# A change to a kernel

A Trainium2 kernel in raw Bass. Each change is traced through the code before it is run; then its result is given, and at the end why.

## The inputs

From the reference program:

~~~python
kernel_name = 'mk_seq_postln_d2_jaxref_r8_3b80ca'
~~~

The reference program's inputs, by name, type and shape:

~~~text
L0_attn_x: float32 [1, 1024, 256]
L0_attn_z: float32 [4, 256, 256]
L0_attn_W_bc: float32 [128, 256]
L0_attn_W_dt: float32 [256, 64]
L0_attn_b_dt: float32 [256]
L0_attn_A_log: float32 [256, 32]
L0_attn_D_param: float32 [256]
L0_ffn_wq_gate: int32 [704, 256]
L0_ffn_s_gate: float32 [704]
L0_ffn_wq_up: int32 [704, 256]
L0_ffn_s_up: float32 [704]
L0_ffn_wq_down: int32 [256, 704]
L0_ffn_s_down: float32 [256]
L1_attn_W_in_states: float32 [512, 256]
L1_attn_W_in_gates: float32 [512, 256]
L1_attn_conv_w: float32 [512, 4]
L1_attn_conv_b: float32 [512]
L1_attn_W_dt: float32 [128, 512]
L1_attn_W_b: float32 [16, 512]
L1_attn_W_c: float32 [16, 512]
L1_attn_W_dtproj: float32 [512, 128]
L1_attn_b_dtproj: float32 [512]
L1_attn_A_log: float32 [512, 16]
L1_attn_D: float32 [512]
L1_attn_W_out: float32 [256, 512]
L1_ffn_ln1_w: float32 [256]
L1_ffn_ln2_w: float32 [256]
L1_ffn_wq: float32 [256, 2048]
L1_ffn_wk: float32 [256, 2048]
L1_ffn_wv: float32 [256, 2048]
L1_ffn_wo: float32 [2048, 256]
L1_ffn_gate_w: float32 [16, 256]
L1_ffn_eg_w: float32 [16, 176, 256]
L1_ffn_eu_w: float32 [16, 176, 256]
L1_ffn_ed_w: float32 [16, 256, 176]
L1_ffn_sg_w: float32 [352, 256]
L1_ffn_su_w: float32 [352, 256]
L1_ffn_sd_w: float32 [256, 352]
~~~

## The kernel

This version passes the check below. Parts that the changes do not touch are left out, as marked.

~~~python
from collections import deque
from contextlib import ExitStack
from dataclasses import dataclass
from functools import partial
import numpy as np
import concourse.bass as bass
from concourse import mybir
ALU = mybir.AluOpType
ACT = mybir.ActivationFunctionType
AX = mybir.AxisListType
F32 = mybir.dt.float32
BF16 = mybir.dt.bfloat16
I32 = mybir.dt.int32
P = 128
TOKENS, DIM = 1024, 256
SIZES = (256, 256, 256, 256)
CHUNKS, LAST = len(SIZES), len(SIZES) - 1
START = [sum(SIZES[:c]) for c in range(CHUNKS)]
T, TB = max(SIZES), max(SIZES) // P
KD = DIM // P
# ... lines 21 to 23 left out
FT = -(-HIDDEN0 // P)
# ... lines 25 to 29 left out
HEADS, HEAD = 16, 128
EXPERTS, TOPK, EXPERT_I, SHARED_I = 16, 6, 176, 352
# ... lines 32 to 36 left out
PARTS = 3
# ... lines 38 to 56 left out
for _name, _n in (("b_dt0", KD), ("A_log0", KD * STATE0), ("D0", KD), ("s_gate", FT), ("s_up", FT),
                  ("s_down", KD), ("conv_w", K1 * TAPS), ("conv_b", K1), ("b_dt1", K1),
# ... lines 59 to 71 left out
    return range(max(kb - START[c] // P, 0), blocks(c))
SCORED = [(c, h, qb) for c in range(CHUNKS) for h in range(HEADS) for qb in range(blocks(c))]
PRODUCTS = [(c, h, j) for c in range(CHUNKS) for h in range(HEADS) for j in range(key_groups(c))]
class Signal:
    def __init__(self, sem, per, step=1):
        self.sem, self.per, self.step = sem, per, step
    def at(self, c, i=-1):
        return (c * self.per + (i if i >= 0 else self.per + i) + 1) * self.step
class Order:
    def __init__(self, sem):
        self.sem, self.count = sem, 0
    def tick(self):
        self.count += 1
        return self.sem, 1
class Stream:
    def __init__(self, engine):
        self.engine, self.passed = engine, {}
    def wait_ge(self, signal, c, i=-1):
        self.wait_value(signal.sem, signal.at(c, i))
    def wait_value(self, sem, value):
        if value > 0 and self.passed.get(id(sem), 0) < value:
            self.passed[id(sem)] = value
            self.engine.wait_ge(sem, value)
class Idle:
# ... lines 96 to 102 stand in the diff
    fetch_head = rms_square = rms_mean = rms_scale = rms_turn = residual = place = make_v = make_qk = nothing
    score = invert = turn = apply = even_out = turn_out = project_out = nothing
    fetch_expert = store = route = route_rank = route_pick = turn_weights = up_gate = up = weigh_up = down = nothing
    finish_sum = finish = nothing
SCORES, WORK, WIDE, ANY = ((0,), (1,)), ((2,), (3,), (4,)), ((0, 1),), ((0,), (1,), (2,), (3,), (4,))
SCANS, WIDE_SCANS = ((5,), (6,), (7,)), ((5, 6),)
@dataclass
class Stage:
    run: partial
    parts: tuple
    after: tuple = ()
    gives: tuple = ()
    bank: tuple = ()
    among: tuple = WORK
    until: tuple = ()
    lag: float = 0.2
# ... lines 119 to 125 stand in the diff
    return "dve", sum(0.155 + 0.00104 * n for n in widths)
def act(*widths):
    return "act", sum(0.16 + 0.00086 * n for n in widths)
def pool(*widths):
    return "pool", sum(0.02 + 0.00245 * n for n in widths)
POOL_POWER = "pool", 0.75
DMA = "sp", 0.3
TABLE = 1.3
class Lane:
    def __init__(self, stages, bonus=0.0, window=12):
        self.stages, self.bonus, self.window = stages, bonus, window
        self.queue, self.over = deque(), False
    def candidates(self):
        while len(self.queue) < self.window and not self.over:
            stage = next(self.stages, "over")
            if stage == "over":
                self.over = True
            elif stage is None:
                break
            else:
                self.queue.append([stage, 0, 0.0])
        blocked = set()
        for entry in self.queue:
            stage, i, _ = entry
# ... lines 150 to 157 left out
class Units:
    def __init__(self, p, reached):
        self.p, self.reached, self.order, self.next = p, reached, [], [(0, 0), (0, 0)]
# ... lines 161 to 163 left out
    def choose(self):
# ... lines 165 to 169 left out
        if some[1] and (("delta", c1, 1 + k1 // STATE1) in self.reached or not some[0]):
            return 1
        return 0 if some[0] else None
    def fetches(self):
        total = CHUNKS * sum(UNITS)
# ... lines 175 to 188 left out
    def each(self):
        for g in range(CHUNKS * sum(UNITS)):
# ... lines 191 to 193 left out
    def decays(self):
        for unit in self.each():
# ... lines 196 to 199 left out
            after = [("delta", c, 0 if layer == 0 else 1 + k // STATE1)]
# ... lines 201 to 207 left out
    def drives(self):
        for unit in self.each():
# ... lines 210 to 213 left out
            after = [("delta", c, 0 if layer == 0 else 1 + k // STATE1), ("rows", g)]
# ... lines 215 to 227 left out
    def weighs(self):
        for unit in self.each():
# ... lines 230 to 234 left out
            if g >= SLOTS:
                b = g - SLOTS
                bc, bl, bk = self.order[b]
                after.append(("add", b + 1 if bc and bk % STATES[bl] == 0 else b))
# ... lines 239 to 249 left out
    def adds(self):
        for unit in self.each():
# ... lines 252 to 257 left out
            if c == 0 and n == 0:
                yield Stage(run, (pe(size, size),), (("weigh", g),), (("add", g),), ("sum", layer, half), SCORES,
                            ("y", 0, layer + half))
            elif c == 0:
                yield Stage(run, (pe(size, size),), (("weigh", g),), (("add", g),))
            elif n:
                after = [("weigh", g)]
                if n == 1 and layer == 0:
                    after.append(("tok", c - 1, 0))
                elif n == 1 and layer == 1 and (half or c > 1):
                    after.append(("y", c, 1) if half else ("y", c - 1, 2))
                yield Stage(run, (pool(PAIR * size),), tuple(after), (("add", g),))
    def skips(self):
        for unit in self.each():
            if unit is None:
                yield None
                continue
            g, c, layer, k = unit
            half, n = divmod(k, STATES[layer])
            if n == STATES[layer] - 1:
                run = partial(self.p.skip1, c, half) if layer else partial(self.p.skip0, c)
                yield Stage(run, (dve(SIZES[c], SIZES[c]),), (("add", g),), (("y", c, layer + half),))
class Chain:
    def __init__(self, p):
        self.p = p
    def lanes(self):
# ... lines 284 to 299 stand in the diff
            size = SIZES[c]
            yield Stage(partial(p.load_x, c), (DMA,), (("y", c - 2, 0),) if c > 1 else (), (("x0", c),), lag=4.0)
            yield Stage(partial(p.dbc, c), (pe(size, size), act(size)), (("x0", c), ("first",)),
                        (("dbc", c), ("rows0", c)), ("dbc", c))
            yield Stage(partial(p.project_dt, c), (pe(size, size),), (("dbc", c),), (("dt", c),), ("dt", c),
                        until=("read", "dt", c))
            yield from self.softplus(c, 0, ("dt", c), ("dt", c))
    def normalize(self, c, j):
        p = self.p
        n = blocks(c)
        yield Stage(partial(p.norm_stats, c, j), (("dve", 0.9 + 0.7 * n), POOL_POWER), (("tok", c, j),),
                    (("rstd", c, j),))
        after = (("out", c - 2),) if j == 2 and c > 1 else ()
        gives = (("x3", c), ("normed", c, j)) if j == 2 else (("normed", c, j),)
        yield Stage(partial(p.norm_scale, c, j), (dve(*[DIM] * n),), (("rstd", c, j), *after), gives,
                    user=("ffn", c) if j == 0 else ())
    def to_channels(self, c, j):
        p = self.p
        gives = (("xT", c, j),) + ((("scratch", "ffn", c),) if j else ())
        yield Stage(partial(p.to_channels, c, j), (pe_turn(2 * blocks(c)), act(2 * SIZES[c])),
                    (("normed", c, j),), gives, ("ch", c, j))
    def between(self, c):
        p = self.p
        size, n = SIZES[c], blocks(c)
# ... lines 324 to 327 left out
        for i in range(FT):
            yield Stage(partial(p.ffn_up, c, i), (pe(*[size] * 4), act(size), dve(size, size)),
                        (("xT", c, 0), ("adjusted", 1)),
                        (("hid", c, i),), ("ffn", c, i))
        yield Stage(partial(p.ffn_down, c), (pe(*[size] * 12), dve(size, size)),
                    (("hid", c, FT - 1), ("adjusted", 2)), (("s", c),), ("down", c))
# ... lines 334 to 347 left out
        yield Stage(partial(p.x_proj, c), (pe(*[size] * 8), act(size, size)),
                    (("conv", c, K1 - 1), ("adjusted", 3)), (("ts", c), ("rows1", c)), ("x", c))
        for g in range(2):
            yield Stage(partial(p.project_delta, c, g), (pe(size, size),), (("ts", c),), (("delta_mm", c, g),),
                        ("delta", c, g), until=("read", "delta", c, g))
            yield from self.softplus(c, 1 + g, ("delta_mm", c, g), ("delta", c, g))
# ... lines 354 to 356 left out
    def behind(self, c):
        p = self.p
        size, n = SIZES[c], blocks(c)
# ... lines 360 to 363 left out
        yield Stage(partial(p.to_tokens, c, 2), (pe_turn(2 * n),), (("s2", c),),
                    (("tok", c, 2), ("scratch", "y", c)), ("tok", c, 2), until=("normed", c, 2))
# ... lines 366 to 373 left out
def load_lane(p):
    for i in range(len(LOADS)):
        yield Stage(partial(p.load, i), (DMA,), (("scan", i + 1),), (("in", i),), lag=6.0)
def chore_lane(p):
    for i, us in enumerate((1.8, 1.0, 1.2, 0.5)):
        yield Stage(partial(p.chore, i), (("dve", us),), (("in", (FFN_LOADS if i < 3 else MAMBA_LOADS) - 1),),
                    (("adjusted", i),))
class Attention:
# ... lines 382 to 388 left out
    def rms(self, c, r, given):
        p, size, n = self.p, SIZES[c], blocks(c)
# ... lines 391 to 393 left out
        yield Stage(partial(p.rms_square, c, r), (act(*[DIM + 200] * n),), (given, *free), (("squared", c, r),),
# ... lines 395 to 420 left out
    def projections(self):
        p = self.p
        for c in range(CHUNKS):
            size, n = SIZES[c], blocks(c)
            for h in range(HEADS):
                given = (("hT", c, 0), ("head_w", c, h), *self.kv_free(c, h))
                yield Stage(partial(p.make_v, c, h), (pe(*[HEAD] * 2 * n), act(size)), given,
                            (("v", c, h), ("v_mm", c, h)), ("v", c, h))
                bc, bh = divmod(c * HEADS + h - 2, HEADS)
                if bc >= 0:
                    given += (("scored", bc, bh),)
                yield Stage(partial(p.make_qk, c, h), (pe(*[size] * 4), act(size, size)), given,
# ... lines 433 to 447 left out
    def products(self):
        p = self.p
        def turn(i):
            c, h, j = PRODUCTS[i]
            pairs = sum(len(queries_of(c, kb)) for kb in group_keys(c, j))
# ... lines 453 to 461 left out
        def apply(i):
            c, h, j = PRODUCTS[i]
            pairs = sum(len(queries_of(c, kb)) for kb in group_keys(c, j))
# ... lines 465 to 554 left out
def weave(p):
# ... lines 556 to 562 left out
    while True:
# ... lines 564 to 611 left out
        if i == len(stage.parts) - 1:
# ... lines 613 to 615 left out
            for event in ends:
                if event not in LOADED:
                    reached[event] = over + stage.lag
                if event[0] == "scratch":
# ... lines 620 to 624 left out
        if ("weigh", CHUNKS * sum(UNITS) - 1) in reached and not scans_over:
# ... lines 626 to 630 left out
        self.bank, self.order, self.users, self.holders = weave(Idle())
# ... lines 632 to 649 left out
def build_program(nc, d, out):
    ctx = ExitStack()
    with ctx:
# ... lines 653 to 658 left out
        def signal(name, per, step=1):
            return Signal(semaphore(name), per, step)
# ... lines 661 to 668 left out
        def bank_of(*use):
            return shared[plan.bank[use]]
# ... lines 671 to 696 left out
        def col(name, i=0, rows=P):
            at, _ = COLS[name]
            return cols[0:rows, at + i:at + i + 1]
        x0s = many("x0T", 2, [P, KD, T])
        dbc = sb("dbcT", [P, T])
        delta0s, delta1 = many("delta0T", 2, [P, KD, T]), sb("delta1T", [P, K1, T])
        w0s, w1 = many("w0T", 2, [P, KD, T]), sb("w1T", [P, K1, T])
        hid = sb("hiddenT", [P, FT, T])
# ... lines 705 to 752 left out
        first_in = semaphore("first_in")
        ffn_in = semaphore("ffn_in")
        mamba_in = semaphore("mamba_in")
        moe_in = semaphore("moe_in")
        FIRST_IN, FFN_IN, MAMBA_IN, MOE_IN = 4 * 16, 3 * 16, 4 * 16, 6 * 16
        zeroed = Signal(semaphore("zeroed"), 5)
        a_raised = Signal(semaphore("a_raised"), 2)
        a_ready = Signal(semaphore("a_ready"), 3)
        halved = Signal(semaphore("halved"), 3)
        adjusted = Signal(semaphore("weights_adjusted"), 4)
        rows_in = [semaphore(f"rows_in{i}") for i in range(len(rows))]
        decayed = semaphore("decayed")
        driven = semaphore("driven")
        scanned = semaphore("scanned")
        weighed = semaphore("weighed")
        carried = semaphore("carried")
        added = semaphore("added")
        summed = semaphore("summed")
        skipped0 = signal("skipped0", KD)
        skipped1 = signal("skipped1", K1)
        x0_in = [Signal(semaphore(f"x0_in{i}"), 1, 16) for i in range(2)]
        dbc_mm = signal("dbc_mm", 1)
        dbc_ready = signal("dbc_ready", 1)
        rows_stored = [signal("rows0_stored", 2, 16), signal("rows1_stored", 2, 16)]
        dt_mm = signal("dt_mm", 1)
# ... lines 778 to 783 stand in the diff
        tok_mm = signal("to_tokens_mm", 3)
        var_ready = signal("var_ready", 3)
        rstd = signal("rstd", 3)
        normed = signal("normed", 3)
        ch_mm = signal("to_channels_mm", 2)
        xT_ready = signal("xT_ready", 2)
        up_mm = signal("ffn_up_mm", FT)
        ffn_tanh = signal("ffn_tanh", FT)
        ffn_gated = signal("ffn_gated", FT)
        hid_ready = signal("hid_ready", FT)
        down_mm = signal("ffn_down_mm", 1)
        ffn_added = signal("ffn_added", 1)
        hs_mm = signal("hs_mm", 2)
        hs_in = signal("hs_in", 2)
        gate_mm = signal("gate_mm", 2)
        gate_tanh = signal("gate_tanh", 2)
        gate_ready = signal("gate_ready", 2)
        conv_done = signal("conv_done", K1)
        conv_tanh = signal("conv_tanh", K1)
        hs_ready = signal("hs_ready", K1)
        pad_ready = signal("pad_ready", K1)
        x_mm = signal("x_proj_mm", 1)
        bc_ready = signal("bc_ready", 1)
        ts_ready = signal("time_step_ready", 1)
# ... lines 808 to 828 left out
        exped = semaphore("exped")
# ... lines 830 to 859 left out
        def wait_unit(e, sem, c, layer, k=-1):
# ... lines 861 to 868 left out
        def wait_slot_free(e, c, layer, k):
            before = plan.unit[c, layer, k] - len(state)
            if before >= 0:
                bc, bl, bk = plan.order[before]
# ... lines 873 to 882 left out
        def sum_of(c, layer, half):
            if c == 0:
                return bank_of("sum", layer, half)[:, 0:PAIR * SIZES[0]].rearrange("p (a b) -> p a b", a=PAIR)
# ... lines 886 to 894 left out
        def wait_scratch(e, *user):
            at = plan.users.index(user)
            if not at:
                return
            kind, *which = plan.users[at - 1]
            if kind == "ffn":
                e.wait_ge(ch_mm, which[0], 1)
            elif kind == "y":
                e.wait_ge(tok_mm, which[0], 2)
            elif kind == "softplus":
                c, g = which
                e.wait_ge(delta_ready[1 if g else 0], c, g - 1 if g else 0)
# ... lines 907 to 917 left out
        def turns(c, h, j):
            return HEADS * sum(key_groups(b) for b in range(c)) + h * key_groups(c) + j + 1
        def moved(c, h, j):
            mine = on_scalar(c, j)
            before = sum(HEADS * sum(on_scalar(b, i) == mine for i in range(key_groups(b))) for b in range(c))
            a_head = sum(on_scalar(c, i) == mine for i in range(key_groups(c)))
            return before + h * a_head + sum(on_scalar(c, i) == mine for i in range(j + 1))
# ... lines 925 to 965 left out
        def by_tile(t, size):
            return t.rearrange("p (a b) -> p a b", b=size)
        class Sync(Idle):
# ... lines 969 to 975 left out
            def load_x(self, c):
# ... lines 977 to 979 left out
            def load(self, i):
# ... lines 981 to 984 left out
                if name in whole:
                    to = whole[name][:, :, :]
                elif name in words:
                    to = words[name][:, :].bitcast(I32)
                else:
                    to = w_dtproj[:, :]
                loaded = ffn_in if i < FFN_LOADS else mamba_in if i < MAMBA_LOADS else moe_in
                self.dma(to, d[name]).then_inc(loaded, 16)
# ... lines 993 to 1039 left out
        class Tensor(Idle):
# ... lines 1041 to 1049 left out
            def take(self, use, signal_, c, n=-1):
                return self.take_bank(plan.bank[use], signal_.sem, signal_.at(c, n))
            def project(self, to, weights, moving):
                instruction = None
                for k, (weight, m) in enumerate(zip(weights, moving)):
                    instruction = self.matmul(to, weight, m, start=k == 0, stop=k == len(weights) - 1)
# ... lines 1056 to 1061 left out
            def add_up(self, g, c, layer, k):
# ... lines 1063 to 1065 left out
                if n == 0:
                    signal_, i = (skipped1, PAIR * half + 1) if layer else (skipped0, KD - 1)
                    self.take(("sum", layer, half), signal_, c, i)
                e.wait_value(weighed, g + 1)
                tiles = slot_of(c, layer, k)
                to = sum_of(c, layer, half)
                for i in range(PAIR):
                    done = self.matmul(to[:, i, :], ident[:, :], tiles[:, i, :], start=n == 0 and i == 0,
                                       stop=n == STATES[layer] - 1, skip_group_check=True)
                done.then_inc(summed, 1)
            def dbc(self, c):
# ... lines 1077 to 1079 left out
                b, x0 = self.take(("dbc", c), dbc_ready, c), x0s[c % 2]
                self.project(b[:, 0:size], [w_bc0[:, k, :] for k in range(KD)],
                             [x0[:, k, 0:size] for k in range(KD)]).then_inc(dbc_mm.sem, 1)
            def project_dt(self, c):
                size = SIZES[c]
                self.e.wait_ge(dbc_ready, c)
                b = self.take(("dt", c), sp_x[0], c)
                for k in range(KD):
                    mm = self.project(b[:, k * size:(k + 1) * size], [w_dt0[:, k * P:(k + 1) * P]],
                                      [dbc[0:RANK0, 0:size]])
                mm.then_inc(dt_mm.sem, 1)
            def to_tokens(self, c, j):
                self.e.wait_ge((skipped0, ffn_added, mamba_added)[j], c)
                b = self.take(("tok", c, j), normed, c, j)
                src = by_tile(s[:, 0:KD * SIZES[c]], SIZES[c]) if j else sum0[:, :, 0:SIZES[c]]
# ... lines 1095 to 1112 left out
            def ffn_down(self, c):
# ... lines 1114 to 1117 left out
                for k in range(KD):
                    mm = self.project(b[:, k * size:(k + 1) * size],
                                      [w_down0[0:n[i], i, k * P:(k + 1) * P] for i in range(FT)],
                                      [hid[0:n[i], i, 0:size] for i in range(FT)])
# ... lines 1122 to 1142 left out
            def project_delta(self, c, g):
                size = SIZES[c]
                self.e.wait_ge(ts_ready, c)
                b = self.take(("delta", c, g), sp_x[1], c, 2 * g + 1)
# ... lines 1147 to 1189 left out
            def score(self, c, h, qb):
# ... lines 1191 to 1196 left out
                sides, to = score_bank(c, h, qb)
# ... lines 1198 to 1200 left out
                for at in range(0, n_keys, BANK):
                    upto = min(at + BANK, n_keys)
                    self.matmul(to[:, at:upto], q[h % 2][:, qb * P:(qb + 1) * P], tile[:, 0, at:upto],
                                start=True, stop=upto < n_keys)
                self.matmul(to[:, n_keys - P:n_keys], ident_b[:, :], mask_b[:, :], start=False,
# ... lines 1206 to 1214 left out
            def apply(self, c, h, j):
# ... lines 1216 to 1221 left out
                b = bank_of("ao", c, h)
# ... lines 1223 to 1254 left out
            def turn_weights(self, c):
                self.e.wait_ge(split_ready, c)
                b = self.take(("weights", c), cw_ready, c)
                to = b[0:PARTS * EXPERTS, 0:SIZES[c] // 2].bitcast(BF16)
                for tb in range(blocks(c)):
                    mm = self.transpose(to[:, tb * P:(tb + 1) * P], cw_b[:, tb, :], ident_b[:, :])
# ... lines 1261 to 1288 left out
            def down(self, c, g):
# ... lines 1290 to 1296 left out
                b = bank_of("acc", c)
# ... lines 1298 to 1306 left out
        class Scalar(Idle):
# ... lines 1308 to 1316 left out
            def decay(self, g, c, layer, k):
                e, size, (half, n) = self.e, SIZES[c], part_of(layer, k)
                e.wait_ge(a_ready, 0, 1)
                e.wait_ge(delta_ready[layer], c, half)
                before = g - len(scan_bank)
                if before >= 0:
                    unit = plan.order[before]
                    if unit in plan.carry_of:
                        e.wait_value(carried, plan.carry_of[unit] + 1)
                    else:
                        e.wait_value(weighed, before + 1)
                to = unit_bank(g, size)
                for i in range(PAIR):
                    kt = PAIR * half + i
                    done = self.activation(to[:, i * size:(i + 1) * size], delta_of(layer, c)[:, kt, 0:size], ACT.Exp,
                                           scale=a_rate[layer][:, kt, n:n + 1])
                done.then_inc(decayed, 1)
            def carry(self, g, c, layer, k):
                if c == LAST:
                    return
                half, n = part_of(layer, k)
                self.e.wait_value(weighed, g + 1)
                states = by_tile(unit_bank(g, SIZES[c]), SIZES[c])
                self.activation(h_end[layer][:, n, PAIR * half:PAIR * (half + 1)], states[:, :, SIZES[c] - 1],
                                ACT.Copy).then_inc(carried, 1)
            def dbc(self, c):
                e, size = self.e, SIZES[c]
                e.wait_ge(dbc_mm, c)
                e.wait_ge(dt_mm, c - 1)
                e.wait_ge(rows_stored[0], c - 1)
                self.activation(dbc[:, 0:size], bank_of("dbc", c)[:, 0:size], ACT.Copy).then_inc(dbc_ready.sem, 1)
                e.wait_ge(dbc_ready, c)
# ... lines 1349 to 1355 stand in the diff
                if layer:
                    e.wait_ge(delta_mm, c, half)
                else:
                    e.wait_ge(dt_mm, c)
                wait_scratch(e, "softplus", c, g)
# ... lines 1361 to 1372 stand in the diff
                e.wait_ge(ch_mm, c, j)
                e.wait_ge((ffn_added, mamba_added)[j], c - 1)
                self.activation(xT[j][:, :, 0:size], by_tile(bank_of("ch", c, j)[:, 0:KD * size], size),
                                ACT.Copy).then_inc(xT_ready.sem, 1)
            def ffn_up(self, c, i):
                e, n, size = self.e, min(P, HIDDEN0 - i * P), SIZES[c]
                e.wait_ge(up_mm, c, i)
                e.wait_ge(halved, 0, 1)
                wait_scratch(e, "ffn", c)
                self.activation(hid[0:n, i, 0:size], bank_of("ffn", c, i)[0:n, 0:size], ACT.Tanh,
                                scale=half_b1[0:n, i:i + 1]).then_inc(ffn_tanh.sem, 1)
            def hs(self, c, g):
                e, size = self.e, SIZES[c]
                e.wait_ge(hs_mm, c, g)
                e.wait_ge(pad_ready, c - 1)
                e.wait_ge(y_gated, c - 1)
                if c == 0:
                    e.wait_ge(zeroed, 0)
                self.activation(pad_hs[:, 2 * g:2 * g + 2, TAPS - 1:TAPS - 1 + size],
                                by_tile(bank_of("hs", c, g)[:, 0:2 * size], size), ACT.Copy).then_inc(hs_in.sem, 1)
            def conv_silu(self, c, kt):
                e, size = self.e, SIZES[c]
                e.wait_ge(pad_ready, c, kt)
                self.activation(gate[:, kt, 0:size], hs[:, kt, 0:size], ACT.Tanh,
                                scale=0.5).then_inc(conv_tanh.sem, 1)
            def x_proj(self, c):
                e, size = self.e, SIZES[c]
                b = bank_of("x", c)
                e.wait_ge(x_mm, c)
                e.wait_ge(rows_stored[1], c - 1)
                self.activation(bc1[:, 0:size], b[0:2 * STATE1, size:2 * size], ACT.Copy).then_inc(bc_ready.sem, 1)
                e.wait_ge(delta_mm, c - 1)
                self.activation(time_step[:, 0:size], b[:, 0:size], ACT.Copy).then_inc(ts_ready.sem, 1)
# ... lines 1406 to 1409 left out
            def gate(self, c, g):
# ... lines 1411 to 1413 left out
                self.activation(gate[:, 2 * g:2 * g + 2, 0:size],
                                by_tile(bank_of("gate", c, g)[:, 0:2 * size], size), ACT.Tanh,
# ... lines 1416 to 1427 left out
            def rms_turn(self, c, r):
# ... lines 1429 to 1435 left out
                b = bank_of("rms", c, r)
                for k in range(KD):
                    done = self.activation(hTs[r][:, k, 0:size], b[:, k * size:(k + 1) * size], ACT.Copy,
                                           scale=col(("ln1", "ln2")[r], k))
                done.then_inc(hT_ready[r].sem, 1)
            def make_v(self, c, h):
# ... lines 1442 to 1444 left out
                self.activation(kv[kv_slot(c, h)][:, 1, START[c]:START[c] + SIZES[c]],
                                bank_of("v", c, h)[:, 0:SIZES[c]], ACT.Copy).then_inc(v_ready.sem, 1)
            def make_qk(self, c, h):
                e, b, size = self.e, bank_of("qk", c, h), SIZES[c]
# ... lines 1449 to 1453 left out
                self.activation(q[h % 2][:, 0:size], b[:, 0:size], ACT.Copy, scale=SCALE).then_inc(q_ready.sem, 1)
                wait_kv_free(e, c, h)
                self.activation(tile[:, 0, START[c]:START[c] + size], b[:, size:2 * size],
                                ACT.Copy).then_inc(k_ready.sem, 1)
# ... lines 1458 to 1466 left out
            def score(self, c, h, qb):
# ... lines 1468 to 1473 left out
                self.activation(probs[probs_at(c, h, qb)][:, 0:n_keys], b[:, 0:n_keys], ACT.Exp,
                                bias=st[:, 0, qb:qb + 1], accum_out=st[:, 1, qb:qb + 1]).then_inc(exped, 1)
            def turn(self, c, h, j):
# ... lines 1477 to 1481 left out
                src, dst = bank_of("turn", c, h, j), pt_of(c, h, j)
                for lo, hi in spans(c, j):
                    done = self.activation(dst[:, lo:hi], src[:, lo:hi], ACT.Copy)
                done.then_inc(pt_scalar, 1)
            def even_out(self, c, h):
                e, b = self.e, bank_of("ao", c, h)
# ... lines 1488 to 1490 left out
                for qb in range(blocks(c)):
                    done = self.activation(ao[h % 2][:, qb, :], b[:, qb * HEAD:(qb + 1) * HEAD], ACT.Copy,
                                           scale=soft[h % len(soft)][:, 2, qb:qb + 1])
                done.then_inc(ao_ready.sem, 1)
            def turn_out(self, c, h):
# ... lines 1496 to 1499 left out
                self.activation(aot[g % len(aot)][:, 0:SIZES[c]], bank_of("out", c, h)[:, 0:SIZES[c]],
                                ACT.Copy).then_inc(aot_ready.sem, 1)
# ... lines 1502 to 1505 left out
            def turn_weights(self, c):
# ... lines 1507 to 1509 left out
                src = bank_of("weights", c)[0:PARTS * EXPERTS, 0:size // 2].bitcast(BF16)
                self.activation(cwT_b[:, 0:size], src, ACT.Copy).then_inc(cw_ready.sem, 1)
            def up_gate(self, c, g):
# ... lines 1513 to 1518 left out
                self.activation(hh[g % len(hh)][:, 0:upto], bank_of("moe_gate", c, g)[:, 0:upto], ACT.Tanh,
                                scale=0.5).then_inc(moe_tanh.sem, 1)
        class Vector(Idle):
            engine = "dve"
            def __init__(self, e, order):
                self.e, self.order = e, order
                self.tt, self.ts = e.engine.tensor_tensor, e.engine.tensor_scalar
                self.stt, self.copy = e.engine.scalar_tensor_tensor, e.engine.tensor_copy
            def settle(self):
                self.e.wait_value(self.order.sem, self.order.count)
            def begin(self):
# ... lines 1530 to 1535 left out
                for i, tile in enumerate((a0, a1)):
                    e.wait_ge(a_raised, 0, i)
                    self.ts(tile[:, :, :], tile[:, :, :], -1.0, None, ALU.mult).then_inc(a_ready.sem, 1)
                e.wait_value(first_in, FIRST_IN)
                at = {name: slice(lo, lo + n) for name, (lo, n) in COLS.items()}
                self.ts(d0_plus1[:, :], cols[:, at["D0"]], 1.0, None, ALU.add).then_inc(a_ready.sem, 1)
                self.ts(half_d1[:, :], cols[:, at["D1"]], 0.5, None, ALU.mult).then_inc(halved.sem, 1)
                self.ts(half_b1[:, :], cols[:, at["s_gate"]], 0.5, None, ALU.mult).then_inc(halved.sem, 1)
                self.stt(gate_up[:, :], cols[:, at["s_gate"]], 0.5, cols[:, at["s_up"]], ALU.mult,
                         ALU.mult).then_inc(halved.sem, 1)
                e.wait_ge(zeroed, 0)
            def chore(self, i):
                e = self.e
                if i < 3:
                    e.wait_value(ffn_in, FFN_IN)
                    weight = (wq_gate, wq_up, wq_down)[i]
                    self.ts(weight[:, :, :].bitcast(F32), weight[:, :, :], -ZERO_POINT, None,
                            ALU.add).then_inc(adjusted.sem, 1)
                elif i == 3:
                    e.wait_value(mamba_in, MAMBA_IN)
                    self.ts(w_x1[:, :, :], w_x1[:, :, :], 0.5, None, ALU.mult).then_inc(adjusted.sem, 1)
            def scan(self, i, g, c, layer, k):
# ... lines 1558 to 1564 left out
                states = unit_bank(g, size)[:, i * size:(i + 1) * size]
                done = e.engine.tensor_tensor_scan(states, states, drive[g % len(drive)][:, i, 0:size],
                                                   h_end[layer][:, n, kt:kt + 1], ALU.mult, ALU.add)
                if i == PAIR - 1:
                    done.then_inc(scanned, 1)
            def weigh(self, g, c, layer, k):
                e, size = self.e, SIZES[c]
                e.wait_value(scanned, g + 1)
                wait_rows(e, g)
                wait_slot_free(e, c, layer, k)
                self.tt(slot_of(c, layer, k), by_tile(unit_bank(g, size), size), rows_of(g, c, 1),
                        ALU.mult).then_inc(weighed, 1)
            def skip0(self, c):
                e, y, size = self.e, sum_of(c, 0, 0), SIZES[c]
                wait_sum(e, c, 0, 0)
                e.wait_ge(a_ready, 0)
                for k in range(KD):
                    self.stt(sum0[:, k, 0:size], x0s[c % 2][:, k, 0:size], d0_plus1[:, k:k + 1], y[:, k, :],
                             ALU.mult, ALU.add).then_inc(skipped0.sem, 1)
            def skip1(self, c, half):
                e, y, size = self.e, sum_of(c, 1, half), SIZES[c]
                wait_sum(e, c, 1, half)
                e.wait_ge(halved, 0, 0)
                for i in range(PAIR):
# ... lines 1589 to 1623 stand in the diff
                    self.stt(to_w, hs[:, 2 * half:2 * half + 2, 0:size], 0.5, to, ALU.mult,
                             ALU.mult).then_inc(w_ready[1].sem, 1)
                else:
                    e.wait_ge(x0_in[c % 2], c // 2)
                    self.tt(to_w, to, x0s[c % 2][:, :, 0:size], ALU.mult).then_inc(w_ready[0].sem, 1)
            def statistics(self, x, st):
                for tb, tokens in enumerate(x):
                    self.e.engine.bn_stats(st[:, tb, 0:6], tokens).then_inc(*self.order.tick())
                self.settle()
                for tb in range(len(x)):
                    self.e.engine.bn_aggr(st[:, tb, 6:8], st[:, tb, 0:6]).then_inc(*self.order.tick())
                self.settle()
                return self.ts(st[:, 0:len(x), 8], st[:, 0:len(x), 7], LN_EPS, None, ALU.add)
            def scaled(self, to, x, st):
                for tb, (t, tokens) in enumerate(zip(to, x)):
                    done = self.ts(t, tokens, st[:, tb, 6:7], st[:, tb, 9:10], ALU.subtract, ALU.mult)
                return done
            def tokens(self, c, j):
                return [bank_of("tok", c, j)[:, tb * DIM:(tb + 1) * DIM] for tb in range(blocks(c))]
            def norm_stats(self, c, j):
                self.e.wait_ge(tok_mm, c, j)
                self.statistics(self.tokens(c, j), stats[(3 * c + j) % 2]).then_inc(var_ready.sem, 1)
            def norm_scale(self, c, j):
                e, st, x = self.e, stats[(3 * c + j) % 2], self.tokens(c, j)
                e.wait_ge(rstd, c, j)
                if j < 2:
                    if j == 0:
                        wait_scratch(e, "ffn", c)
                    to = [xn[:, tb * DIM:(tb + 1) * DIM] for tb in range(blocks(c))]
                else:
                    e.wait_ge(moe_added, c - 2)
                    to = [x3[c % 2][:, tb, :] for tb in range(blocks(c))]
                self.scaled(to, x, st).then_inc(normed.sem, 1)
            def ffn_up(self, c, i):
                e, n, size = self.e, min(P, HIDDEN0 - i * P), SIZES[c]
                b, to = bank_of("ffn", c, i), hid[0:n, i, 0:size]
                e.wait_ge(ffn_tanh, c, i)
                self.stt(to, to, 1.0, b[0:n, 0:size], ALU.add, ALU.mult).then_inc(ffn_gated.sem, 1)
                e.wait_ge(halved, 0)
                e.wait_ge(ffn_gated, c, i)
                self.stt(to, b[0:n, size:2 * size], gate_up[0:n, i:i + 1], to, ALU.mult,
                         ALU.mult).then_inc(hid_ready.sem, 1)
            def ffn_down(self, c):
                e, size, b = self.e, SIZES[c], bank_of("down", c)
                e.wait_ge(down_mm, c)
                e.wait_ge(ch_mm, c, 0)
                for k in range(KD):
                    done = self.stt(s[:, k * size:(k + 1) * size], b[:, k * size:(k + 1) * size], col("s_down", k),
                                    xT[0][:, k, 0:size], ALU.mult, ALU.add)
                done.then_inc(ffn_added.sem, 1)
            def conv_taps(self, c, kt):
# ... lines 1675 to 1677 left out
                self.ts(hs[:, kt, 0:size], pad_hs[:, kt, 0:size], col("conv_w", kt * TAPS), col("conv_b", kt),
                        ALU.mult, ALU.add).then_inc(*self.order.tick())
                for j in range(1, TAPS):
                    self.settle()
                    done = self.stt(hs[:, kt, 0:size], pad_hs[:, kt, j:j + size], col("conv_w", kt * TAPS + j),
                                    hs[:, kt, 0:size], ALU.mult, ALU.add)
                    done.then_inc(*(self.order.tick() if j < TAPS - 1 else (conv_done.sem, 1)))
                e.wait_ge(conv_done, c, kt)
                self.copy(pad_hs[:, kt, 0:TAPS - 1], pad_hs[:, kt, size:size + TAPS - 1]).then_inc(pad_ready.sem, 1)
            def conv_silu(self, c, kt):
                e, size = self.e, SIZES[c]
                e.wait_ge(conv_tanh, c, kt)
                self.stt(hs[:, kt, 0:size], gate[:, kt, 0:size], 1.0, hs[:, kt, 0:size], ALU.add,
                         ALU.mult).then_inc(hs_ready.sem, 1)
            def gate(self, c, g):
                e, size = self.e, SIZES[c]
                to = gate[:, 2 * g:2 * g + 2, 0:size]
                e.wait_ge(gate_tanh, c, g)
                self.stt(to, to, 1.0, by_tile(bank_of("gate", c, g)[:, 0:2 * size], size), ALU.add,
                         ALU.mult).then_inc(gate_ready.sem, 1)
            def gate_y(self, c):
# ... lines 1699 to 1701 left out
                self.stt(hs[:, :, 0:size], gate[:, :, 0:size], 0.5, hs[:, :, 0:size], ALU.mult,
                         ALU.mult).then_inc(y_gated.sem, 1)
            def project_y(self, c):
# ... lines 1705 to 1707 left out
                self.tt(by_tile(s[:, 0:upto], size), by_tile(bank_of("y", c)[:, 0:upto], size),
                        xT[1][:, :, 0:size], ALU.add).then_inc(mamba_added.sem, 1)
            def rms_mean(self, c, r):
                e, st, n = self.e, stats_b[r], blocks(c)
                e.wait_ge(squared[r], c)
                self.ts(st[:, 0:n, 1], st[:, 0:n, 0], 1.0 / DIM, RMS_EPS, ALU.mult, ALU.add).then_inc(mean_sq[r].sem, 1)
            def rms_scale(self, c, r):
                e, st, x, n = self.e, stats_b[r], (x3[c % 2], x4)[r], blocks(c)
                e.wait_ge(rms_ready[r], c)
                for tb in range(n):
                    done = self.ts(hn[:, tb, :], x[:, tb, :], st[:, tb, 2:3], None, ALU.mult)
# ... lines 1719 to 1731 left out
            def turn(self, c, h, j):
# ... lines 1733 to 1737 left out
                src, dst = bank_of("turn", c, h, j), pt_of(c, h, j)
# ... lines 1739 to 1741 left out
            def project_out(self, c, g):
# ... lines 1743 to 1748 left out
                x, b = (x4 if g else x3[c % 2]), bank_of("wo", c, g)
                self.tt(flat(x4[:, 0:n, :]), b[:, 0:n * DIM], flat(x[:, 0:n, :]), ALU.add).then_inc(x4_ready.sem, 1)
# ... lines 1751 to 1756 left out
            def route(self, c):
                e, n = self.e, blocks(c)
                logits = bank_of("route", c)[:, 0:n * EXPERTS].rearrange("p (a b) -> p a b", b=EXPERTS)
# ... lines 1760 to 1762 left out
                e.engine.reduce_max(small[0], logits, AX.X).then_inc(*self.order.tick())
                self.settle()
                self.tt(ex, logits, self.over(c, small[0]), ALU.subtract).then_inc(logits_ready.sem, 1)
            def route_rank(self, c):
                e, tt, n = self.e, self.tt, blocks(c)
# ... lines 1768 to 1771 left out
                total(small[1], ex, AX.X).then_inc(*self.order.tick())
                self.settle()
                e.engine.reciprocal(small[1], small[1]).then_inc(*self.order.tick())
                self.settle()
                tt(prob, ex, self.over(c, small[1]), ALU.mult).then_inc(*self.order.tick())
                mine = prob.unsqueeze(3).to_broadcast(pairs_shape)
                other = prob.unsqueeze(2).to_broadcast(pairs_shape)
                before = (earlier[:, :].rearrange("p (a b) -> p a b", b=EXPERTS).unsqueeze(1)
                          .to_broadcast(pairs_shape))
                above, equal = (t[:, 0:n * EXPERTS * EXPERTS].rearrange("p (a b c) -> p a b c", a=n, c=EXPERTS)
# ... lines 1782 to 1784 left out
                self.settle()
                tt(above, other, mine, ALU.is_gt).then_inc(*self.order.tick())
                tt(equal, other, mine, ALU.is_equal).then_inc(*self.order.tick())
                self.settle()
                tt(equal, equal, before, ALU.mult).then_inc(*self.order.tick())
                self.settle()
                tt(above, above, equal, ALU.add).then_inc(*self.order.tick())
                self.settle()
                total(keep, above, AX.X).then_inc(*self.order.tick())
            def route_pick(self, c):
                e, tt, ts, n = self.e, self.tt, self.ts, blocks(c)
                _, prob, keep, chosen, cw, small = self.routing(c)
                total = e.engine.reduce_sum
                self.settle()
                ts(keep, keep, TOPK - 0.5, None, ALU.is_lt).then_inc(*self.order.tick())
                self.settle()
                tt(chosen, prob, keep, ALU.mult).then_inc(*self.order.tick())
                self.settle()
                total(small[2], chosen, AX.X).then_inc(*self.order.tick())
                self.settle()
                e.engine.reciprocal(small[3], small[2]).then_inc(*self.order.tick())
                self.settle()
                tt(cw, chosen, self.over(c, small[3]), ALU.mult).then_inc(*self.order.tick())
                for part in range(PARTS):
                    here = cw_b[:, 0:n, part * EXPERTS:(part + 1) * EXPERTS]
                    self.settle()
                    if part < PARTS - 1:
                        self.copy(here, cw).then_inc(*self.order.tick())
                        self.settle()
                        tt(cw, cw, here, ALU.subtract).then_inc(*self.order.tick())
                    else:
                        self.copy(here, cw).then_inc(split_ready.sem, 1)
            def up_gate(self, c, g):
                e, upto = self.e, len(GROUPS[g]) * SIZES[c]
                to = hh[g % len(hh)][:, 0:upto]
                e.wait_ge(moe_tanh, c, g)
                self.stt(to, to, 1.0, bank_of("moe_gate", c, g)[:, 0:upto], ALU.add,
                         ALU.mult).then_inc(moe_gated.sem, 1)
            def up(self, c, g):
                e, upto = self.e, len(GROUPS[g]) * SIZES[c]
                to = hh[g % len(hh)][:, 0:upto]
                e.wait_ge(moe_gated, c, g)
                e.wait_ge(moe_up_mm, c, g)
                self.stt(to, bank_of("moe_up", c, g)[:, 0:upto], 0.5, to, ALU.mult, ALU.mult).then_inc(moe_up.sem, 1)
            def weigh_up(self, c, g):
# ... lines 1830 to 1832 left out
                to = hh[g % len(hh)][:, 0:upto]
                e.wait_ge(moe_up, c, g)
                e.wait_ge(weigh_mm, c, g - SHARED_GROUPS)
                self.tt(to, to, bank_of("moe_weigh", c, g)[:, 0:upto], ALU.mult).then_inc(moe_weighed.sem, 1)
            def finish_sum(self, c):
# ... lines 1838 to 1840 left out
                self.tt(flat(x4[:, 0:n, :]), bank_of("acc", c)[:, 0:n * DIM], flat(x3[c % 2][:, 0:n, :]),
                        ALU.add).then_inc(moe_added.sem, 1)
# ... lines 1843 to 1850 left out
        class Pool(Idle):
            engine = "pool"
            def __init__(self, e):
                self.e, self.tt = e, e.engine.tensor_tensor
            def drive(self, g, c, layer, k):
# ... lines 1856 to 1859 left out
                self.tt(drive[g % len(drive)][:, :, 0:size], w_of(layer, c)[:, PAIR * half:PAIR * (half + 1), 0:size],
                        rows_of(g, c, 0), ALU.mult).then_inc(driven, 1)
            def add_up(self, g, c, layer, k):
# ... lines 1863 to 1866 left out
                to = sum_of(c, layer, half)
                if n > 1:
                    e.wait_value(added, plan.add_of[c, layer, k - 1] + 1)
                    so_far = to
# ... lines 1871 to 1878 left out
                self.tt(to, so_far, slot_of(c, layer, k), ALU.add).then_inc(added, 1)
            def to_power(self, st, to, of, n):
                return self.tt(st[:, 0:n, to], st[:, 0:n, of], neg_half[:, 0:n], ALU.pow)
# ... lines 1882 to 1888 left out
            def residual(self, c):
                self.e.wait_ge(x4_ready, c)
                x, n = x3[c % 2], blocks(c)
                self.tt(flat(x[:, 0:n, :]), flat(x[:, 0:n, :]), flat(x4[:, 0:n, :]),
                        ALU.add).then_inc(residual.sem, 1)
# ... lines 1894 to 1897 left out
        vector = Vector(Stream(nc.vector), Order(semaphore("vector_order")))
# ... lines 1899 to 1913 left out
def columns(a):
# ... lines 1915 to 1920 left out
def kernel(**inputs):
# ... lines 1922 to 1924 left out
    per_partition = {
        "b_dt0": a["L0_attn_b_dt"], "A_log0": a["L0_attn_A_log"], "D0": a["L0_attn_D_param"],
        "s_gate": a["L0_ffn_s_gate"], "s_up": a["L0_ffn_s_up"], "s_down": a["L0_ffn_s_down"],
        "conv_w": a["L1_attn_conv_w"], "conv_b": a["L1_attn_conv_b"], "b_dt1": a["L1_attn_b_dtproj"],
# ... lines 1929 to 1948 left out
    arrays = {
        "x0T": tiles_of(a["L0_attn_x"][0].T),
        "cols": np.concatenate([columns(per_partition[n]) for n in COLS], axis=1),
# ... lines 1952 to 1978 left out
~~~

## The check

Each version is built for the chip and then run in the instruction-level simulator with its race detector on. The run must end, and the outputs must be finite and agree with the reference within bounds. A version can fail by a data race, a semaphore race, a deadlock, NaN or inf, wrong values, a read of memory that it has not written, or a refusal by the build. The simulator fills memory that was never written with NaN and refuses most reads of bytes that still belong to an earlier tile.

## Change 1, to the kernel above

~~~diff
--- before.py
+++ after.py
@@ -96,7 +96,7 @@
     engine = None
     def nothing(self, *_):
         pass
-    load = load_x = dbc = project_dt = softplus_abs = softplus_x = softplus_log = softplus_sum = chore = nothing
+    load = load_x = dbc = project_dt = softplus_in = softplus_log = softplus_sum = chore = nothing
     fetch = decay = drive = scan = weigh = carry = add_up = skip0 = skip1 = nothing
     to_tokens = norm_stats = norm_scale = to_channels = ffn_up = ffn_down = hs = nothing
     conv_taps = conv_silu = x_proj = project_delta = gate = gate_y = project_y = nothing
@@ -119,7 +119,7 @@
     user: tuple = ()
     holder: tuple = ()
 def pe(*columns):
-    return "pe", sum(0.018 + 0.00175 * n for n in columns)
+    return "pe", sum(0.025 + 0.0019 * n for n in columns)
 def pe_turn(n):
     return "pe", 0.13 * n
 def dve(*widths):
@@ -284,16 +284,14 @@
         return [Lane(self.first(), 1.0, 8), Lane(self.second(), 1.5, 16)]
     def softplus(self, c, g, given, use):
         p, size, layer = self.p, SIZES[c], min(g, 1)
-        yield Stage(partial(p.softplus_abs, c, g), (act(size, size),), (given,), (("abs", c, g),),
+        yield Stage(partial(p.softplus_in, c, g), (act(*[size] * 4),), (given,), (("in", c, g), ("read", *use)),
                     user=("softplus", c, g))
-        yield Stage(partial(p.softplus_x, c, g), (dve(size, size),), (("abs", c, g),),
-                    (("x", c, g), ("read", *use)))
-        yield Stage(partial(p.softplus_log, c, g), (("act", 2 * TABLE + act(2 * size, 2 * size)[1]),),
-                    (("abs", c, g),), (("log", c, g),))
+        yield Stage(partial(p.softplus_log, c, g), (("act", 2 * TABLE + act(*[2 * size] * 3)[1]),),
+                    (("in", c, g),), (("log", c, g),))
         b = c - 1 if layer else c - 2
         before = (("decays", b, layer), ("drives", b, layer)) if b >= 0 else ()
-        yield Stage(partial(p.softplus_sum, c, g), (dve(size, *[2 * size] * 5),),
-                    (("log", c, g), ("x", c, g), *before), (("delta", c, g), ("scratch", "softplus", c, g)))
+        yield Stage(partial(p.softplus_sum, c, g), (dve(*[2 * size] * 5),),
+                    (("log", c, g), *before), (("delta", c, g), ("scratch", "softplus", c, g)))
     def first(self):
         p = self.p
         for c in range(CHUNKS):
@@ -778,6 +776,7 @@
         sp_abs = [signal("softplus0_abs", 2), signal("softplus1_abs", 4)]
         sp_exp = [signal("softplus0_exp", 1), signal("softplus1_exp", 2)]
         sp_ln = [signal("softplus0_ln", 1), signal("softplus1_ln", 2)]
+        sp_above = [signal("softplus0_above", 1), signal("softplus1_above", 2)]
         sp_x = [signal("softplus0_x", 2), signal("softplus1_x", 4)]
         delta_ready = [signal("delta0_ready", 1), signal("delta1_ready", 2)]
         w_ready = [signal("w0_ready", 1), signal("w1_ready", 2)]
@@ -1349,7 +1348,7 @@
                 for k in range(2):
                     self.dma(bc_of(0, c)[:, k, :], dbc[RANK0 + k * STATE0:RANK0 + (k + 1) * STATE0, 0:size]
                              ).then_inc(rows_stored[0].sem, 16)
-            def softplus_abs(self, c, g):
+            def softplus_in(self, c, g):
                 e, size, layer, half = self.e, SIZES[c], min(g, 1), max(g - 1, 0)
                 name = "b_dt1" if layer else "b_dt0"
                 b = bank_of("delta", c, half) if layer else bank_of("dt", c)
@@ -1361,12 +1360,17 @@
                 for k in range(2):
                     self.activation(hid[:, 2 + k, 0:size], b[:, k * size:(k + 1) * size], ACT.Abs,
                                     bias=col(name, 2 * half + k)).then_inc(sp_abs[layer].sem, 1)
+                for k in range(2):
+                    self.activation(hid[:, k, 0:size], b[:, k * size:(k + 1) * size], ACT.Relu,
+                                    bias=col(name, 2 * half + k)).then_inc(sp_x[layer].sem, 1)
             def softplus_log(self, c, g):
                 e, size, layer, half = self.e, SIZES[c], min(g, 1), max(g - 1, 0)
                 es, ls = hid[:, 2:4, 0:size], hid[:, 4:6, 0:size]
+                above = by_tile(s[:, 0:KD * size], size)
                 e.wait_ge(sp_abs[layer], c, 2 * half + 1)
                 self.activation(es, es, ACT.Exp, scale=-1.0).then_inc(sp_exp[layer].sem, 1)
                 e.wait_ge(sp_exp[layer], c, half)
+                self.activation(above, es, ACT.Copy, bias=1.0).then_inc(sp_above[layer].sem, 1)
                 self.activation(ls, es, ACT.Ln, bias=1.0).then_inc(sp_ln[layer].sem, 1)
             def to_channels(self, c, j):
                 e, size = self.e, SIZES[c]
@@ -1589,35 +1593,23 @@
                     kt = PAIR * half + i
                     self.stt(hs[:, kt, 0:size], hs[:, kt, 0:size], half_d1[:, kt:kt + 1], y[:, i, :], ALU.mult,
                              ALU.add).then_inc(skipped1.sem, 1)
-            def softplus_x(self, c, g):
-                e, size, layer, half = self.e, SIZES[c], min(g, 1), max(g - 1, 0)
-                name = "b_dt1" if layer else "b_dt0"
-                b = bank_of("delta", c, half) if layer else bank_of("dt", c)
-                wait_scratch(e, "softplus", c, g)
-                e.wait_ge(sp_abs[layer], c, 2 * half + 1)
-                for k in range(2):
-                    self.ts(hid[:, k, 0:size], b[:, k * size:(k + 1) * size], col(name, 2 * half + k), 0.0, ALU.add,
-                            ALU.max).then_inc(sp_x[layer].sem, 1)
             def softplus_sum(self, c, g):
                 e, size, layer, half = self.e, SIZES[c], min(g, 1), max(g - 1, 0)
                 xs, es, ls = (hid[:, 2 * i:2 * i + 2, 0:size] for i in range(3))
-                cs = by_tile(s[:, 0:KD * size], size)
+                above = by_tile(s[:, 0:KD * size], size)
                 to, to_w = (t(layer, c)[:, 2 * half:2 * half + 2, 0:size] for t in (delta_of, w_of))
-                e.wait_ge(sp_exp[layer], c, half)
-                self.settle()
-                self.ts(cs, es, 1.0, -1.0, ALU.add, ALU.add).then_inc(*self.order.tick())
-                e.wait_ge(sp_ln[layer], c, half)
-                self.settle()
-                self.tt(ls, ls, cs, ALU.min).then_inc(*self.order.tick())
-                self.settle()
-                self.tt(cs, es, cs, ALU.subtract).then_inc(*self.order.tick())
+                e.wait_ge(sp_above[layer], c, half)
                 e.wait_ge(sp_x[layer], c, 2 * half + 1)
                 self.settle()
-                self.tt(cs, cs, xs, ALU.add).then_inc(*self.order.tick())
+                self.stt(es, above, 1.0, es, ALU.subtract, ALU.subtract).then_inc(*self.order.tick())
+                e.wait_ge(sp_ln[layer], c, half)
+                self.stt(ls, above, 1.0, ls, ALU.subtract, ALU.min).then_inc(*self.order.tick())
+                self.settle()
+                self.tt(xs, xs, es, ALU.subtract).then_inc(*self.order.tick())
                 self.settle()
                 wait_unit(e, decayed, c - 1 if layer else c - 2, layer)
                 wait_unit(e, driven, c - 1 if layer else c - 2, layer)
-                self.tt(to, cs, ls, ALU.add).then_inc(delta_ready[layer].sem, 1)
+                self.tt(to, xs, ls, ALU.add).then_inc(delta_ready[layer].sem, 1)
                 e.wait_ge(delta_ready[layer], c, half)
                 if layer:
                     e.wait_ge(hs_ready, c)
~~~

### Trace

1. Hunks in the diff's order.
 - `Idle`: `softplus_abs` and `softplus_x` are replaced by `softplus_in`.
 - `pe`: planning cost constants only.
 - `Chain.softplus`: four stages become three. The event `("read", *use)` is now given by the Scalar stage. `softplus_sum` is planned after `("log", c, g)`.
 - Signals: new `sp_above`, two semaphores, per 1 and 2.
 - Scalar `softplus_in`: adds two Relu from PSUM to `hid[:, 0:2]`, incrementing `sp_x`.
 - Scalar `softplus_log`: adds a Copy with bias 1.0 from `es` (`hid[:, 2:4]`) to `above` (`s`), incrementing `sp_above`.
 - Vector: `softplus_x` is removed. `softplus_sum` is rewritten and now writes `es`, `ls` and `xs` in place.

2. `Idle` and the stages. `softplus_in`, `softplus_log` and `softplus_sum` each have a no-op in `Idle` and a method on an engine. The stage parts are act, act, dve, matching Scalar, Scalar, Vector. The event `("in", c, g)` has three fields and the load lane's `("in", i)` has two, so the keys differ. `pe` only moves the plan. These places close.

3. Counts of `sp_x`. The signal has per 2 for layer 0 and per 4 for layer 1. For c=0, g=0, the two Relu bring `softplus0_x` to 2, and `sp_x[0].at(0, 1)` is 2. For g=1, half=0, `softplus1_x` reaches 2 and `at(0, 1)` is 2. For g=2, half=1, it reaches 4 and `at(0, 3)` is 4. For c=3, g=2 the wait is (12+3+1)=16, and 4 chunks of 4 increments give 16. The increments left Vector together with `softplus_x`, so each still happens once.

4. Does the PSUM bank leave too early? `project_dt` takes its bank with `sp_x[0], c`, and `project_delta` with `sp_x[1], c, 2 * g + 1`. The Abs instructions stand before the Relu instructions on the Scalar queue, which the Trainium skill (TensorE page) describes as strict FIFO, and Relu is the last reader of the bank. The Vector read of this bank is gone. One engine therefore reads it, and a collision of Scalar and Vector on it is not added.

5. Scratch `s` and `hid`. The removed `softplus_x` held Vector's `wait_scratch(e, "softplus", c, g)`. The first writer of `s` is now the Scalar Copy. Scalar's `softplus_in` keeps `wait_scratch(e, "softplus", c, g)` before all its writes, and `softplus_log` comes after it in Scalar's stream. For a previous user of kind softplus it waits on `delta_ready`, whose producer `self.tt(to, xs, ls, ALU.add)` follows every read of `s` on Vector. For kinds ffn and y it waits on `ch_mm` and `tok_mm`. Vector's own writes in `softplus_sum` follow `sp_above` and `sp_x`, which Scalar raises only behind that wait. The scratch turn is kept.

6. Values handed from Scalar to Vector. `sp_above` counts 1 per chunk in layer 0, so `at(3, 0)` is 4. In layer 1 it counts 2 per chunk, so `at(3, 1)` is 8. The Copy comes after `e.wait_ge(sp_exp[layer], c, half)` on Scalar, so a Vector wait on `sp_above` also covers the Exp write of `es`. `xs` is covered by `sp_x`. Both inputs of the first `stt` have been written.

7. Arithmetic. With E = exp(-|x|) and A = fl(E+1), the first Vector result is (A-1)-E. The second is min(A-1, ln A). Then `xs - es` is relu(x) - (A-1) + E, and adding `ls` gives relu(x) + E - (A-1) + min(A-1, ln A). The old code formed `es - cs + xs + ls` with `cs` = (E+1)-1, which is the same expression. All tiles are SBUF and the two-input `stt` is already used so. The values agree if the accesses are ordered.

8. Is `es` free when Vector overwrites it? Scalar issues:
`self.activation(above, es, ACT.Copy, bias=1.0).then_inc(sp_above[layer].sem, 1)`
`self.activation(ls, es, ACT.Ln, bias=1.0).then_inc(sp_ln[layer].sem, 1)`
Ln reads `es`, that is `hid[:, 2:4, 0:256]`, after the Copy that raises `sp_above`. Vector issues:
`e.wait_ge(sp_above[layer], c, half)`
`e.wait_ge(sp_x[layer], c, 2 * half + 1)`
`self.settle()`
`self.stt(es, above, 1.0, es, ALU.subtract, ALU.subtract)`
The output is `es` itself. The wait `e.wait_ge(sp_ln[layer], c, half)` stands after this write.

9. Tests of that suspicion for c=0, g=0. `sp_above` reaches 1 when the Copy ends, and at that point Ln has not finished reading 512 elements per partition. `sp_x` reached 2 earlier, in `softplus_in`. `settle` waits only on `vector_order`, counting Vector's own instructions. The `stt` may therefore write `hid[:, 2:4]` while Ln reads it. The stage dependency `("log", c, g)` only governs the order in which `weave` emits stages. It puts no wait into Vector's stream. `Stream` could already have passed a higher `sp_ln` value only if an earlier wait asked for it, and `sp_ln.at(0, 0)` = 1 is asked for the first time one line later. Nothing orders the pair.

10. Other trips. For c=1, g=2, half=1, `sp_above[1].at(1, 1)` is 4, reached before the Ln that brings `sp_ln[1]` to 4. The last waited value of `sp_ln[1]` is 3. For c=3, g=2 the pair is 8 against an earlier 7. The same gap exists in all twelve softplus passes. The old code only read `es` on Vector, so reading beside Ln was harmless there.

11. Remaining accesses. The `ls` write follows the `sp_ln` wait and touches `hid[:, 4:6]`, disjoint from the `es` output in front of it. A `settle` then precedes `xs - es`, and another precedes the final add. Scalar never waits on the new Vector results within a pass, so no cycle appears. The total of semaphores cannot be formed, since several declarations are left out.

12. Weighing. Bank release, scratch turns, counts and arithmetic hold. The in-place `es` write on Vector is ordered after the Copy but not after Ln on Scalar, on every schedule and from the first pass. The race detector should report this write against read on `hid`. Finite wrong logs could follow, but the unordered pair is met first. The forecast is a data race.

Verdict before the run: it fails with a data race (chance of passing: 3 in 100).

### Result

The version failed with a data race.

~~~text
RaceCondition: Single-core race (core 0)
WRITE(hiddenT) without proper synchronization with prior op READ(hiddenT) which is Activation instruction #12, but this WRITE is only synchronized with Activation instructions through #11.
Prior Instruction I-5662 : ACT Activation out=[dt.float32@hiddenT_set+1024:[[1536, 128], [1, 512]]] in=[dt.float32@hiddenT_set+512:[[1536, 128], [1, 512]], 1, 1, 0] func=ActivationFunctionType.Ln  update:S[softplus0_ln]++1
Current Instruction I-8757 : DVE TensorScalarPtr wait:S[softplus0_x]>=2 out=[dt.float32@hiddenT_set+512:[[1536, 128], [1, 512]]] in=[dt.float32@sT_set:[[512, 128], [1, 512]], 1, dt.float32@hiddenT_set+512:[[1536, 128], [1, 512]]] op0=AluOpType.subtract reverse0=False op1=AluOpType.subtract reverse1=False apply_transpose=False is_tensor_scalar_addr=False is_scalar_tensor_tensor=True is_tensor_tensor_scan=False negate_second_output=False  update:S[vector_order]++1
~~~

## Trying a fix

Step 8 found this fault. The READ of `hiddenT_set+512` is the Ln, Activation instruction #12, which raises `softplus0_ln`; the DVE WRITE there is the first `stt`. Its waits, ending in `softplus0_x` >= 2, reach only #11, the Copy. The `sp_ln` wait has to stand before that write.

~~~diff
--- before.py
+++ after.py
@@ -1602,6 +1602,6 @@
                 e.wait_ge(sp_x[layer], c, 2 * half + 1)
                 self.settle()
+                e.wait_ge(sp_ln[layer], c, half)
                 self.stt(es, above, 1.0, es, ALU.subtract, ALU.subtract).then_inc(*self.order.tick())
-                e.wait_ge(sp_ln[layer], c, half)
                 self.stt(ls, above, 1.0, ls, ALU.subtract, ALU.min).then_inc(*self.order.tick())
                 self.settle()
~~~

With `sp_ln` awaited first, the Ln has finished reading `es` before the in-place `stt` in all twelve passes, and counts and tiles stay the same. Scalar raises `sp_ln` without waiting on this pass's Vector results, so no cycle appears. The remaining risk is a hidden race on `s` or `hid` between users, or a planning order changed by the new stages; the scratch waits traced earlier appear to cover both. Chance of passing: 88 in 100.

The patched version passed the check.

The run confirms that no read of `es` by Ln is left open when Vector overwrites it, in the simulator; the patched version was not run on a chip. The patch cures the fault. It gives up the overlap of the first `stt` with Ln, and the kept wait on `sp_above` orders nothing more, since Scalar raises `sp_ln` behind the Copy. No run tested the change's other hunks alone.

## Why change 1 failed

The rule comes from the message and the code: a write must be ordered after every earlier read of its bytes, and an increment from one reader does not cover a reader queued behind it. Before the change Vector only read `es`, and the result of `es - cs` went to `cs`.

The Trainium skill's architecture page calls unsynchronised access by two engines a real hazard, so a chip could feed Ln overwritten values. How often is not known.

The trace in hindsight. The forecast of a data race was right. Steps 8 and 9 decided it, and both hold.

The values of step 10 hold when recounted: `sp_ln[1]` has been waited to 3 when `sp_above[1]` reaches 4 (c=1, half 1), and to 7 when it reaches 8 (c=3). There are 4 × 3 = 12 passes.

The patched version passes with the scratch turn, the bank release by `sp_x` and the arithmetic of steps 3 to 7 unchanged. Its build also settles the semaphore total that step 11 left open.

To carry over. When a rewrite makes an operation write in place over a buffer that was only read before, check that its waits cover every reader on other engines, including a reader queued behind the instruction whose semaphore is waited on.
